# A change to a kernel

A Trainium2 kernel in raw Bass. Each change is traced through the code before it is run; then its result is given, and at the end why.

## The inputs

From the reference program:

~~~python
kernel_name = 'mk_adj_preln_d2_adj_r2_6b5831'
~~~

The reference program's inputs, by name, type and shape:

~~~text
x: float32 [128, 128, 256]
adj: int32 [128, 128, 128]
L0_gnn_W: float32 [256, 256]
L0_gnn_a: float32 [512, 1]
L1_gnn_attn_w: float32 [3, 512]
L1_gnn_attn_b: float32 [3]
L1_gnn_W1: float32 [3, 256, 1024]
L1_gnn_b1: float32 [3, 1024]
L1_gnn_W2: float32 [3, 1024, 256]
L1_gnn_b2: float32 [3, 256]
L1_gnn_g1: float32 [3, 256]
L1_gnn_beta1: float32 [3, 256]
L1_gnn_g2: float32 [3, 256]
L1_gnn_beta2: float32 [3, 256]
~~~

## The kernel

This version passes the check below. Parts that the changes do not touch are left out, as marked.

~~~python
from contextlib import ExitStack
import concourse.bass as bass
from concourse import mybir
F32 = mybir.dt.float32
F32R = mybir.dt.float32r
BF16 = mybir.dt.bfloat16
I32 = mybir.dt.int32
ALU = mybir.AluOpType
ACT = mybir.ActivationFunctionType
P = 128
D = 256
G = 4
B = 128
NG = B // G
L = 3
HID = 4 * D
MC = HID // P
DC = D // P
TOPK_ROUNDS = 2
EPS = 1e-5
SLOPE = 0.2
OFF = -2.0 ** 100
RISE = 4.0
FIRST_STEADY, LAST_STEADY = 5, NG - 6
class At:
    def __init__(self, i, a, b):
        self.i, self.a, self.b = i, a, b
    def __mod__(self, c):
        assert c == 2 and self.a % 2 == 0
        return self.b % 2
    def __add__(self, c):
        return At(self.i, self.a, self.b + c)
    def __sub__(self, c):
        return self + (-c)
    def __mul__(self, c):
        return At(self.i, self.a * c, self.b * c)
    def value(self):
        return self.i * self.a + self.b
def peeled(i, n):
    return isinstance(i, int) and i == n
def value(n):
    return n.value() if isinstance(n, At) else n
def here(k):
    return isinstance(k, At) or 0 <= k < NG
UNITS = sorted(((k, l) for k in range(NG) for l in range(L)), key=lambda u: L * u[0] + (L + 1) * u[1])
def seq(k, l):
    if isinstance(k, At):
        return k * L + ((L + 1) * l - L)
    return UNITS.index((k, l))
def earlier(k, l):
    return 0 if peeled(k, 0) else seq(k - 1, l) + 1
def before_last(k, l):
    return seq(k, l) - 1 if isinstance(k, At) else max(seq(k, l) - 1, 0)
def ht_at(k, l):
    return k % 2 if isinstance(k, At) else (seq(k, l) + 1) % 2
def a_at(k, l, m):
    return ((L + 1) * l * MC + m) % 3 if isinstance(k, At) else (seq(k, l) * MC + m) % 3
def ready(k, l):
    return k + 1 if l == 0 else k * 2 + 2
def chunks_before(k, l, m):
    c = seq(k, l) * MC + m
    return c - 2 if isinstance(k, At) else max(c - 2, 0)
def some(n):
    return isinstance(n, At) or n > 0
def settle(eng, held, n):
    if isinstance(n, At):
        eng.sem_inc(held, 1)
def build_program(nc, x, adj, W0, a0, attn_w, attn_b, W1, b1, W2, b2, g1, be1, g2, be2, out):
    ctx = ExitStack()
    with ctx:
        def sb(name, shape, dt=F32):
            return ctx.enter_context(nc.sbuf_tensor(name, [P] + shape, dt))
        def bank(name):
            return ctx.enter_context(nc.psum_tensor(name, [P, 512], F32))
        def sem(name):
            return ctx.enter_context(nc.semaphore(name))
        def flat(ap):
            return ap.rearrange("p a n -> p (a n)")
        w1_hi = sb("w1_hi", [L, DC, HID], F32R)
        w1_lo = sb("w1_lo", [L, DC, HID], F32R)
        w2_hi = sb("w2_hi", [L, MC, D], F32R)
        w2_lo = sb("w2_lo", [L, MC, D], F32R)
# ... lines 83 to 95 left out
        ident = sb("ident", [P])
        minus_half, minus_one, eps_col = (sb(n, [G]) for n in ("minus_half", "minus_one", "eps_col"))
        X = sb("X", [L, G, D])
        H = sb("H", [L, G, D])
        ht_hi = sb("ht_hi", [2, DC, G * P], F32R)
        ht_lo = sb("ht_lo", [2, DC, G * P], F32R)
        A = sb("A", [3, G * P])
# ... lines 103 to 105 left out
        U = sb("U", [G, P])
# ... lines 107 to 121 left out
        def stats_of(name):
            return dict(six=sb(name + "_six", [G, 6]), mv=sb(name + "_mv", [G, 2]), ve=sb(name + "_ve", [G]),
                        nm=sb(name + "_nm", [G]), rstd=sb(name + "_rstd", [G]), nmr=sb(name + "_nmr", [G]))
# ... lines 125 to 127 left out
        nmax, den, rden = (sb("a_" + n, [G]) for n in ("nmax", "den", "rden"))
        e0 = sb("e0", [2, G])
        znmax, zden, zrden = (sb("z_" + n, [G]) for n in ("nmax", "den", "rden"))
        top = sb("top", [TOPK_ROUNDS, G, 8])
        w0_stage = el[:]
        w1_stage = X[:, 1:3].rearrange("p l g d -> p (l g d)").rearrange("p (c n) -> p c n", c=DC)
        w2_stage = H[:, 1:3].rearrange("p l g d -> p (l g d)").rearrange("p (c n) -> p c n", c=MC)
        b2_row = A[:].rearrange("p a n -> p (a n)")[:, 0:L * D]
        a0_row = U[:].rearrange("p g m -> p (g m)").rearrange("p (j d) -> p j d", j=2)
        ps_mm = [bank("ps_mm0"), bank("ps_mm1")]
        ps_ff = [bank("ps_ff0"), bank("ps_ff1")]
        ps_s, ps_ag, ps_ht, ps_0 = bank("ps_s"), bank("ps_ag"), bank("ps_ht"), bank("ps_0")
        mask_park = nc.dram_tensor("mask_park", [NG, P, G * P], BF16, kind="Internal").ap()
        s = {}
        for name in (
            "cols_in", "rows_in", "wij_in", "w0_in", "w0_hi_made", "w0_split", "a0_in", "wa_summed", "wa_turned", "wa_made", "w1_hi_made", "bb_made", "w1_biased", "b1_made", "w1_split", "w2_hi_made", "w2_split",
            "const_made", "ident_zero", "hold_vector", "hold_sync", "hold_pool",
            "adj_in", "mask_parked", "mask_made", "adj_sum", "x1_out", "out_added",
            "xst_six", "xst_mv", "xst_ve", "xst_rstd", "xst_nmr", "x_norm",
            "e0_made", "e0_turned", "z_leaky", "z_masked", "z_maxed", "z_exped",
            "z_rden_made", "z_top1", "z_rest", "z_top2", "z_kept", "z_turned", "pt0_made", "z_mixed", "mix_hi_made", "mix_split", "z_agg",
            "z_out_made", "elu_exped", "elu_plus", "elu_minus", "x1_made",
            "rst_six", "rst_mv", "rst_ve", "rst_rstd", "rst_nmr",
            "sij_made", "sib_made", "sj_turned", "scores_leaky", "masked", "maxed", "exped", "rden_made", "p_turned", "pt_made",
            "agg_made", "y1_made",
# ... lines 153 to 168 left out
        LOW_ON_VECTOR = [1, 3, 5, 7]
        LOW_ON_GPSIMD = [m for m in range(MC) if m not in LOW_ON_VECTOR]
        def row(ap, n):
            return ap.rearrange("(o n) -> o n", o=1).to_broadcast([P, n])
        def schedule(opening, iteration, closing, eng):
            opening()
            for i in range(FIRST_STEADY, LAST_STEADY + 1):
                iteration(i)
            closing()
        block = ctx.enter_context(nc.Block())
        @block.sync
        def _(sp):
            def load_w1(l):
                if l:
                    sp.wait_ge(s["w1_split"], l)
                sp.dma_start(w1_stage, W1[l].rearrange("(c p) n -> p c n", p=P)).then_inc(s_w1[l], 16)
            def load_w2(l):
                if l:
                    sp.wait_ge(s["w2_split"], l)
                sp.dma_start(w2_stage, W2[l].rearrange("(c p) n -> p c n", p=P)).then_inc(s_w2[l], 16)
            def load_a0():
                sp.dma_start(a0_row, row(a0.rearrange("n o -> (n o)"), 2 * D).rearrange("p (j d) -> p j d", j=2)).then_inc(s["a0_in"], 16)
            def load_w0():
                sp.dma_start(w0_stage, W0.rearrange("(c p) n -> p c n", p=P)).then_inc(s["w0_in"], 16)
            def load_wij():
                sp.dma_start(wij_row[:].rearrange("p a b c -> p (a b c)"), row(attn_w.rearrange("l n -> (l n)"), L * 2 * D)).then_inc(s["wij_in"], 16)
                sp.dma_start(b_att[:], row(attn_b, L)).then_inc(s["wij_in"], 16)
            def load_rows():
                for dst, src in ((flat(g1_row[:]), g1), (flat(bb_row[:]), be1), (b2_row, b2), (flat(g2_row[:]), g2), (flat(be2_row[:]), be2)):
                    sp.dma_start(dst, row(src.rearrange("l n -> (l n)"), L * D)).then_inc(s["rows_in"], 16)
            def load_cols():
                with nc.allow_non_contiguous_dma(reason="three short columns, once"):
                    sp.dma_start(g1_col[:], g1.rearrange("l (c p) -> p l c", p=P)).then_inc(s["cols_in"], 16)
                    sp.dma_start(be1_col[:], be1.rearrange("l (c p) -> p l c", p=P)).then_inc(s["cols_in"], 16)
                    sp.dma_start(b1_col[:], b1.rearrange("l (c p) -> p l c", p=P)).then_inc(s["cols_in"], 16)
            def load_x(k):
                if not here(k):
                    return
                if not (peeled(k, 0) or peeled(k, 1)):
                    sp.wait_ge(s["elu_plus"], value(k * 2 - 2))
                    settle(sp, s["hold_sync"], k * 2 - 2)
                sp.dma_start(xr[:, k % 2], x_g[value(k)]).then_inc(s_xin[k % 2], 16)
            def load_adj(k):
                if not here(k):
                    return
                if not peeled(k, 0):
                    sp.wait_ge(s["mask_made"], value(k * 2))
                    settle(sp, s["hold_sync"], k * 2)
                sp.dma_start(adj_sb[:], adj_g[value(k)]).then_inc(s["adj_in"], 16)
            def park_mask(k):
                if not here(k):
                    return
                sp.wait_ge(s["mask_made"], value(k * 2 + 2))
                settle(sp, s["hold_sync"], k * 2 + 2)
                sp.dma_start(mask_park[value(k)], mask_out[:].rearrange("p g m -> p (g m)")).then_inc(s["mask_parked"], 16)
            def store_x1(k):
                if not here(k):
                    return
                sp.wait_ge(s["x1_made"], value(k * 2 + 2))
                settle(sp, s["hold_sync"], k * 2 + 2)
                sp.dma_start(out_g[value(k)], x1[:]).then_inc(s["x1_out"], 16)
            def load_mask(k, l):
                if not here(k):
                    return
                sp.wait_ge(s["mask_parked"], value(k * 16 + 16))
                settle(sp, s["hold_sync"], k * 16 + 16)
                if not peeled(k, 0):
                    sp.wait_ge(s["masked"], value(seq(k - 1, l) + 1))
                    settle(sp, s["hold_sync"], seq(k - 1, l) + 1)
                sp.dma_start(mask_in[:, l].rearrange("p g m -> p (g m)"), mask_park[value(k)]).then_inc(s_mask[l], 16)
            def opening():
                load_x(0)
                load_adj(0)
                load_w0()
                load_a0()
                load_w1(0)
                load_w2(0)
                load_wij()
                load_cols()
                load_x(1)
                load_rows()
                load_w1(1)
                load_adj(1)
                park_mask(0)
                load_mask(0, 0)
                park_mask(1)
                load_w1(2)
                load_w2(1)
                load_mask(0, 1)
                load_x(2)
                store_x1(0)
                load_adj(2)
                load_w2(2)
                store_x1(1)
                load_mask(1, 0)
                load_x(3)
                park_mask(2)
                load_adj(3)
                load_mask(2, 0)
                load_mask(1, 1)
                park_mask(3)
                load_adj(4)
                load_mask(0, 2)
                store_x1(2)
                load_x(4)
                load_mask(2, 1)
                park_mask(4)
                load_adj(5)
                load_x(5)
                load_mask(3, 0)
                park_mask(5)
                store_x1(3)
                load_mask(1, 2)
                store_x1(4)
                load_adj(6)
                load_mask(4, 0)
                load_adj(7)
                load_mask(3, 1)
                load_mask(5, 0)
                load_x(6)
                load_mask(4, 1)
                load_mask(2, 2)
                load_mask(3, 2)
                park_mask(6)
                store_x1(5)
                load_x(7)
                load_x(8)
            def iteration(i):
                load_mask(i + 1, 0)
                load_adj(i + 3)
                load_mask(i, 1)
                load_mask(i - 1, 2)
                park_mask(i + 2)
                store_x1(i + 1)
                load_x(i + 4)
# ... lines 304 to 333 left out
        def _(pool):
            pool.memset(ident[:], 0.0).then_inc(s["ident_zero"], 1)
            pool.wait_ge(s["ident_zero"], 1)
            pool.affine_select(out=ident[:], in_=ident[:], compare_op=ALU.not_equal, fill=1.0, base=0,
                               pattern=[[-1, P]], channel_multiplier=1).then_inc(s["const_made"], 1)
            pool.memset(minus_half[:], -0.5).then_inc(s["const_made"], 1)
            pool.memset(minus_one[:], -1.0).then_inc(s["const_made"], 1)
# ... lines 341 to 352 left out
            def x_coefs(k):
                if not here(k):
                    return
                if peeled(k, 0):
                    pool.wait_ge(s["const_made"], 4)
                coefs("x", k, s["x_norm"])
            def r_coefs(k):
                if not here(k):
                    return
                coefs("r", k, s_x[0])
            def h_coefs(k, l):
                if not here(k):
                    return
                coefs("h", seq(k, l), s["h_norm"])
            def y_coefs(k, l):
                if not here(k):
                    return
                coefs("y", seq(k, l), s["y_norm"])
# ... lines 371 to 385 left out
            def h_bias(k, l, half):
                if not here(k):
                    return
                two = slice(2 * half, 2 * half + 2)
                if peeled(k, 0) and l == 0:
                    pool.wait_ge(s["bb_made"], 1)
                pool.wait_ge(s_scaled[l], value(k * 2 + half + 1))
                pool.tensor_tensor(H[:, l, two], H[:, l, two], bb_row[:, l:l + 1, :].to_broadcast([P, 2, D]),
                                   ALU.add).then_inc(s_res[l], 1)
            def a_low(k, l, m):
                if not here(k):
                    return
                at, free = a_at(k, l, m), chunks_before(k, l, m)
                pool.wait_ge(s["a_hi_made"], value(seq(k, l) * MC + m + 1))
                if some(free):
                    pool.wait_ge(s["mm2_made"], value(free))
                pool.tensor_tensor(a_lo[:, at], A[:, at], a_hi[:, at].bitcast(F32), ALU.subtract).then_inc(s["a_lo_gpsimd"], 1)
            def y_scale(k, l, half):
                if not here(k):
                    return
                two = slice(2 * half, 2 * half + 2)
                pool.wait_ge(s["y_norm"], value(seq(k, l) + 1))
                pool.tensor_tensor(H[:, l, two], H[:, l, two], g2_row[:, l:l + 1, :].to_broadcast([P, 2, D]),
                                   ALU.mult).then_inc(s_yscaled[l], 1)
# ... lines 410 to 424 left out
            def add_out(k):
                if not here(k):
                    return
                pool.wait_ge(s["y_final"], value(k * 2 + 2))
                settle(pool, s["hold_pool"], k)
                pool.wait_ge(s["x1_out"], value(k * 16 + 16))
                settle(pool, s["hold_pool"], k)
                pool.dma_start(out_g[value(k)], H[:, L - 1], accum_op=ALU.add).then_inc(s["out_added"], 16)
# ... lines 433 to 932 left out
        def _(act):
            def w1_high(l):
                act.wait_ge(s_w1[l], 16)
                if l == 0:
                    act.wait_ge(s["cols_in"], 16 * 3)
                for d in range(DC):
                    last = act.activation(w1_hi[:, l, d], w1_stage[:, d], ACT.Identity, scale=g1_col[:, l, d:d + 1])
                last.then_inc(s["w1_hi_made"], 1)
            def w2_high(l):
                act.wait_ge(s_w2[l], 16)
                act.activation(w2_hi[:, l], w2_stage, ACT.Copy).then_inc(s["w2_hi_made"], 1)
            def gelu(k, l, m):
                if not here(k):
                    return
                c, free = seq(k, l) * MC + m, chunks_before(k, l, m)
                if peeled(k, 0) and m == 0:
                    act.wait_ge(s["b1_made"], l + 1)
                    act.wait_ge(s["bb_made"], 1)
                act.wait_ge(s["mm1_made"], value(c + 1))
                if some(free):
                    act.wait_ge(s["mm2_made"], value(free))
                act.activation(A[:, a_at(k, l, m)], ps_mm[m % 2][:], ACT.Gelu,
                               bias=b1_col[:, l, m:m + 1]).then_inc(s["gelu_made"], 1)
            def a_high(k, l, m):
                if not here(k):
                    return
                c, at = seq(k, l) * MC + m, a_at(k, l, m)
                act.wait_ge(s["gelu_made"], value(c + 1))
                act.activation(a_hi[:, at], A[:, at], ACT.Copy).then_inc(s["a_hi_made"], 1)
            def norm(name, n, dst, src, func, done):
                st = stats[name]
                act.wait_ge(s[name + "st_nmr"], value(n + 1))
                for g in range(G):
                    last = act.activation(dst(g), src(g), func, bias=st["nmr"][:, g:g + 1], scale=st["rstd"][:, g:g + 1])
                last.then_inc(done, 1)
            def y_norm(k, l):
                if not here(k):
                    return
                norm("y", seq(k, l), lambda g: H[:, l, g], lambda g: H[:, l, g], ACT.Identity, s["y_norm"])
            def h_norm(k, l):
                if not here(k):
                    return
                norm("h", seq(k, l), lambda g: X[:, l, g], lambda g: X[:, l, g], ACT.Identity, s["h_norm"])
            def r_norm(k):
                if not here(k):
                    return
                if not peeled(k, 0):
                    act.wait_ge(s["h_turned"], value(earlier(k, 0) * 2))
                    act.wait_ge(s_scaled[0], value(k * 2))
                norm("r", k, lambda g: X[:, 0, g], lambda g: x1[:, g], ACT.Relu, s_x[0])
            def x0_norm(k):
                if not here(k):
                    return
                if some(k):
                    act.wait_ge(s["z_mixed"], value(k * 2))
                norm("x", k, lambda g: hn0[:, g], lambda g: xr[:, k % 2, g], ACT.Relu, s["x_norm"])
# ... lines 989 to 1009 left out
            def p_copy(k, l):
                if not here(k):
                    return
                n = seq(k, l)
                act.wait_ge(s["p_turned"], value(n + 1))
                if some(n):
                    act.wait_ge(s["agg_made"], value(n * 2))
                act.activation(pt[:], ps_s[:], ACT.Copy).then_inc(s["pt_made"], 1)
            def ht_high(k, l, d):
                if not here(k):
                    return
                act.wait_ge(s["h_turned"], value(seq(k, l) * 2 + d + 1))
                if some(before_last(k, l)):
                    act.wait_ge(s["mm1_made"], value(before_last(k, l) * MC))
                act.activation(ht_hi[:, ht_at(k, l), d], ps_ht[:], ACT.Copy).then_inc(s["ht_hi_made"], 1)
            def w0_high():
                act.wait_ge(s["w0_in"], 16)
                act.activation(w0_hi[:], w0_stage, ACT.Copy).then_inc(s["w0_hi_made"], 1)
            def wa_copy():
                act.wait_ge(s["wa_turned"], 1)
                act.activation(wa_row[:, 0], ps_0[:, 0:D], ACT.Copy, scale=RISE)
                act.activation(wa_row[:, 1], ps_0[:, D:2 * D], ACT.Copy).then_inc(s["wa_made"], 1)
            def mix_high(k, half):
                if not here(k):
                    return
                n = k * 2 + half
                act.wait_ge(s["z_mixed"], value(n + 1))
                if some(n):
                    act.wait_ge(s["z_agg"], value(n))
                act.activation(flat(mix_hi[:]), ps_0[:], ACT.Copy).then_inc(s["mix_hi_made"], 1)
            def z_leaky(k):
                if not here(k):
                    return
                act.wait_ge(s["e0_turned"], value(k + 1))
                if some(k):
                    act.wait_ge(s["z_turned"], value(k))
                for g in range(G):
                    last = act.activation(U0[:, g], ps_0[:, g * P:(g + 1) * P], ACT.Relu, bias=e0[:, 0, g:g + 1], scale=RISE)
                last.then_inc(s["z_leaky"], 1)
            def z_exps(k):
                if not here(k):
                    return
                act.wait_ge(s["z_maxed"], value(k + 1))
                if some(k):
                    act.wait_ge(s["z_rden_made"], value(k))
                for g in range(G):
                    last = act.activation(U0[:, g], U0[:, g], ACT.Exp, bias=znmax[:, g:g + 1], scale=-1.0, accum_out=zden[:, g:g + 1])
                last.then_inc(s["z_exped"], 1)
            def z_copy(k):
                if not here(k):
                    return
                act.wait_ge(s["z_turned"], value(k + 1))
                if some(k):
                    act.wait_ge(s["z_mixed"], value(k * 2))
                act.activation(pt0, ps_0[:], ACT.Copy).then_inc(s["pt0_made"], 1)
            def elu_exp(k, half):
                if not here(k):
                    return
                n, two = k * 2 + half, slice(2 * half, 2 * half + 2)
                act.wait_ge(s["z_out_made"], value(n + 1))
                if some(n):
                    act.wait_ge(s["x1_made"], value(n))
                act.activation(flat(el[:]), flat(x1[:, two]), ACT.Exp).then_inc(s["elu_exped"], 1)
            def opening():
                x0_norm(0)
                wa_copy()
                z_leaky(0)
                w0_high()
                z_exps(0)
                w1_high(0)
                z_copy(0)
                w2_high(0)
                mix_high(0, 0)
                elu_exp(0, 0)
                mix_high(0, 1)
                x0_norm(1)
                elu_exp(0, 1)
                z_leaky(1)
                w1_high(1)
                r_norm(0)
                z_exps(1)
                leaky(0, 0)
                exps(0, 0)
                p_copy(0, 0)
                z_copy(1)
                mix_high(1, 0)
                w2_high(1)
                h_norm(0, 0)
                ht_high(0, 0, 0)
                mix_high(1, 1)
                elu_exp(1, 0)
                ht_high(0, 0, 1)
                x0_norm(2)
                gelu(0, 0, 0)
                a_high(0, 0, 0)
                gelu(0, 0, 1)
                a_high(0, 0, 1)
                gelu(0, 0, 2)
                a_high(0, 0, 2)
                elu_exp(1, 1)
                w1_high(2)
                gelu(0, 0, 3)
                gelu(0, 0, 4)
                a_high(0, 0, 3)
                a_high(0, 0, 4)
                w2_high(2)
                gelu(0, 0, 5)
                a_high(0, 0, 5)
                gelu(0, 0, 6)
                a_high(0, 0, 6)
                gelu(0, 0, 7)
                a_high(0, 0, 7)
                r_norm(1)
                z_leaky(2)
                leaky(1, 0)
                exps(1, 0)
# ... lines 1126 to 1943 left out
        def _(dve):
            stt, tt, ts = dve.scalar_tensor_tensor, dve.tensor_tensor, dve.tensor_scalar
            def w1_low(l):
                dve.wait_ge(s["w1_hi_made"], l + 1)
                dve.wait_ge(s["w1_biased"], l + 1)
                for d in range(DC):
                    last = stt(out=w1_lo[:, l, d], in0=w1_stage[:, d], scalar=g1_col[:, l, d:d + 1],
                               in1=w1_hi[:, l, d].bitcast(F32), op0=ALU.mult, op1=ALU.subtract)
                last.then_inc(s["w1_split"], 1)
            def w2_low(l):
                dve.wait_ge(s["w2_hi_made"], l + 1)
                tt(w2_lo[:, l], w2_stage, w2_hi[:, l].bitcast(F32), ALU.subtract).then_inc(s["w2_split"], 1)
            def bias_rows():
                dve.wait_ge(s["rows_in"], 16 * 5)
                tt(flat(bb_row[:]), flat(bb_row[:]), b2_row, ALU.add).then_inc(s["bb_made"], 1)
            def bias_cols(l):
                dve.wait_ge(s["w1_biased"], l + 1)
                tt(b1_col[:, l], b1_col[:, l], ps_ff[1 - l % 2][:, l * MC:(l + 1) * MC], ALU.add).then_inc(s["b1_made"], 1)
            def moments(name, n, src):
                st, short = stats[name], name + "st_"
                if some(n):
# ... lines 1965 to 1974 left out
            def x_moments(k):
                if not here(k):
                    return
                dve.wait_ge(s_xin[k % 2], value((k - k % 2) * 8 + 16))
                moments("x", k, lambda g: xr[:, k % 2, g])
            def r_moments(k):
                if not here(k):
                    return
                dve.wait_ge(s["x1_made"], value(k * 2 + 2))
                moments("r", k, lambda g: x1[:, g])
            def masks(k):
                if not here(k):
                    return
                dve.wait_ge(s["adj_in"], value(k * 16 + 16))
                if peeled(k, 0):
                    dve.wait_ge(s["const_made"], 4)
                else:
                    dve.wait_ge(s["z_masked"], value(k))
                    dve.wait_ge(s["mask_parked"], value(k * 16))
                ts(mask0[:], adj_sb[:], 0.0, OFF, ALU.is_le, ALU.mult).then_inc(s["mask_made"], 1)
                tt(adj_sb[:], adj_sb[:], ident[:].rearrange("p (o m) -> p o m", o=1).to_broadcast([P, G, P]),
                   ALU.add).then_inc(s["adj_sum"], 1)
                dve.wait_ge(s["adj_sum"], value(k + 1))
                ts(mask_out[:], adj_sb[:], 0.0, OFF, ALU.is_le, ALU.mult).then_inc(s["mask_made"], 1)
            def w0_low():
                dve.wait_ge(s["w0_hi_made"], 1)
                tt(w0_lo[:], w0_stage, w0_hi[:].bitcast(F32), ALU.subtract).then_inc(s["w0_split"], 1)
            def wa_sums():
                dve.wait_ge(s["w0_in"], 16)
                dve.wait_ge(s["a0_in"], 16)
                for j in range(2):
                    for c in range(DC):
                        last = dve.tensor_tensor_reduce(
                            out=junk0[j][:, c].bitcast(BF16), in0=w0_stage[:, c], in1=a0_row[:, j], scale=1.0, scalar=0.0,
                            op0=ALU.mult, op1=ALU.add, accum_out=wa_col[:, j, c:c + 1])
                last.then_inc(s["wa_summed"], 1)
            def e0_scores(k):
                if not here(k):
                    return
                if peeled(k, 0):
                    dve.wait_ge(s["wa_made"], 1)
                dve.wait_ge(s["x_norm"], value(k + 1))
                settle(dve, s["hold_vector"], k + 1)
                if some(k):
                    dve.wait_ge(s["z_leaky"], value(k))
                settle(dve, s["hold_vector"], k)
                for g in range(G):
                    for j in range(2):
                        last = dve.tensor_tensor_reduce(
                            out=junk0[j][:, g].bitcast(BF16), in0=hn0[:, g], in1=wa_row[:, j], scale=1.0, scalar=0.0,
                            op0=ALU.mult, op1=ALU.add, accum_out=e0[:, j, g:g + 1])
                last.then_inc(s["e0_made"], 1)
            def z_mask(k):
                if not here(k):
                    return
                dve.wait_ge(s["z_leaky"], value(k + 1))
                dve.wait_ge(s["mask_made"], value(k * 2 + 1))
                tt(flat(U0[:]), flat(U0[:]), flat(mask0[:]), ALU.add).then_inc(s["z_masked"], 1)
            def z_max(k):
                if not here(k):
                    return
                dve.wait_ge(s["z_masked"], value(k + 1))
                settle(dve, s["hold_vector"], k + 1)
                for g in range(G):
                    last = dve.tensor_tensor_reduce(out=U0[:, g], in0=ps_0[:, g * P:(g + 1) * P], in1=U0[:, g], scale=-SLOPE,
                                                    scalar=3e38, op0=ALU.add, op1=ALU.min, accum_out=znmax[:, g:g + 1])
                last.then_inc(s["z_maxed"], 1)
            def z_recip(k):
                if not here(k):
                    return
                dve.wait_ge(s["z_exped"], value(k + 1))
                dve.reciprocal(zrden[:], zden[:]).then_inc(s["z_rden_made"], 1)
# ... lines 2047 to 2071 left out
            def mix_low(k, half):
                if not here(k):
                    return
                dve.wait_ge(s["mix_hi_made"], value(k * 2 + half + 1))
                tt(flat(mix_lo[:]), ps_0[:], flat(mix_hi[:]).bitcast(F32), ALU.subtract).then_inc(s["mix_split"], 1)
            def z_out(k, half):
                if not here(k):
                    return
                n = k * 2 + half
                dve.wait_ge(s["z_rden_made"], value(k + 1))
                dve.wait_ge(s["z_agg"], value(n + 1))
                if some(k):
                    dve.wait_ge(s["x1_out"], value(k * 16))
                    dve.wait_ge(s_x[0], value(k))
                for g in range(2):
                    j = 2 * half + g
                    last = ts(x1[:, j], ps_0[:, g * D:(g + 1) * D], zrden[:, j:j + 1], None, ALU.mult)
                last.then_inc(s["z_out_made"], 1)
            def elu(k, half):
                if not here(k):
                    return
                n, two = k * 2 + half, slice(2 * half, 2 * half + 2)
                dve.wait_ge(s["elu_exped"], value(n + 1))
                stt(out=flat(x1[:, two]), in0=flat(x1[:, two]), scalar=0.0, in1=flat(xr[:, k % 2, two]),
                    op0=ALU.max, op1=ALU.add).then_inc(s["elu_plus"], 1)
                ts(flat(el[:]), flat(el[:]), 1.0, -1.0, ALU.min, ALU.add).then_inc(s["elu_minus"], 1)
                dve.wait_ge(s["elu_plus"], value(n + 1))
                dve.wait_ge(s["elu_minus"], value(n + 1))
                tt(flat(x1[:, two]), flat(x1[:, two]), flat(el[:]), ALU.add).then_inc(s["x1_made"], 1)
            def node_scores(k, l):
                if not here(k):
                    return
                n = seq(k, l)
                if peeled(k, 0) and l == 0:
                    dve.wait_ge(s["wij_in"], 16 * 2)
                dve.wait_ge(s_x[l], value(ready(k, l)))
                settle(dve, s["hold_vector"], ready(k, l))
# ... lines 2109 to 2116 left out
            def scores_mask(k, l):
                if not here(k):
                    return
                n = seq(k, l)
                dve.wait_ge(s["scores_leaky"], value(n + 1))
                dve.wait_ge(s_mask[l], value(k * 16 + 16))
                tt(flat(U[:]), flat(U[:]), flat(mask_in[:, l]), ALU.add).then_inc(s["masked"], 1)
            def scores_max(k, l):
                if not here(k):
# ... lines 2126 to 2133 left out
            def recip(k, l):
                if not here(k):
                    return
                n = seq(k, l)
                dve.wait_ge(s["exped"], value(n + 1))
                if some(n):
                    dve.wait_ge(s["y1_made"], value(n * 2))
                dve.reciprocal(rden[:], den[:]).then_inc(s["rden_made"], 1)
            def y1_sum(k, l, half):
# ... lines 2143 to 2147 left out
                for g in range(2):
                    j = 2 * half + g
                    last = stt(out=X[:, l, j], in0=ps_ag[:, g * D:(g + 1) * D], scalar=rden[:, j:j + 1], in1=X[:, l, j],
                               op0=ALU.mult, op1=ALU.add)
                last.then_inc(s["y1_made"], 1)
            def y1_moments(k, l):
                if not here(k):
                    return
                n = seq(k, l)
                dve.wait_ge(s["y1_made"], value(n * 2 + 2))
                moments("h", n, lambda g: X[:, l, g])
            def ht_low(k, l, d):
                if not here(k):
                    return
                n = seq(k, l) * 2 + d
                dve.wait_ge(s["ht_hi_made"], value(n + 1))
                tt(ht_lo[:, ht_at(k, l), d], ps_ht[:], ht_hi[:, ht_at(k, l), d].bitcast(F32), ALU.subtract).then_inc(s["ht_split"], 1)
            def a_low(k, l, m):
                if not here(k):
                    return
                at, free = a_at(k, l, m), chunks_before(k, l, m)
                dve.wait_ge(s["a_hi_made"], value(seq(k, l) * MC + m + 1))
                if some(free):
                    dve.wait_ge(s["mm2_made"], value(free))
                tt(a_lo[:, at], A[:, at], a_hi[:, at].bitcast(F32), ALU.subtract).then_inc(s["a_lo_vector"], 1)
            def y_sum(k, l):
                if not here(k):
# ... lines 2175 to 2182 left out
            def y_moments(k, l):
                if not here(k):
                    return
                n = seq(k, l)
                dve.wait_ge(s["y_made"], value(n + 1))
                moments("y", n, lambda g: H[:, l, g])
            def opening():
# ... lines 2190 to 2195 left out
                z_topk(0)
                w1_low(0)
                w0_low()
                bias_cols(0)
                z_recip(0)
                mix_low(0, 0)
                x_moments(1)
                bias_rows()
                z_out(0, 0)
                w2_low(0)
                mix_low(0, 1)
                masks(1)
                elu(0, 0)
                e0_scores(1)
                z_out(0, 1)
                elu(0, 1)
                r_moments(0)
                z_mask(1)
                z_max(1)
# ... lines 2215 to 2223 left out
                y1_moments(0, 0)
                mix_low(1, 0)
                z_recip(1)
                x_moments(2)
                z_out(1, 0)
                bias_cols(2)
                ht_low(0, 0, 0)
                mix_low(1, 1)
                ht_low(0, 0, 1)
                w2_low(1)
                elu(1, 0)
                z_out(1, 1)
                a_low(0, 0, 1)
                masks(2)
                elu(1, 1)
                w1_low(2)
                a_low(0, 0, 3)
                r_moments(1)
                w2_low(2)
                a_low(0, 0, 5)
                e0_scores(2)
                a_low(0, 0, 7)
                node_scores(1, 0)
                y_sum(0, 0)
                scores_mask(1, 0)
                scores_max(1, 0)
                z_mask(2)
                z_max(2)
# ... lines 2252 to 2854 left out
        def _(pe):
            pe.wait_ge(s["const_made"], 4)
            def mm1(k, l, m):
                if not here(k):
                    return
                c = seq(k, l) * MC + m
                if m == 0:
                    pe.wait_ge(s["ht_split"], value(seq(k, l) * 2 + 2))
                    if peeled(k, 0):
                        pe.wait_ge(s["w1_split"], l + 1)
                if some(c - 1):
                    pe.wait_ge(s["gelu_made"], value(c - 1))
                for d in range(DC):
                    cols = slice(m * P, (m + 1) * P)
                    pe.matmul(ps_mm[m % 2][:], w1_hi[:, l, d, cols], ht_hi[:, ht_at(k, l), d], start=(d == 0), stop=False)
                    pe.matmul(ps_mm[m % 2][:], w1_lo[:, l, d, cols], ht_hi[:, ht_at(k, l), d], start=False, stop=False)
                    last = pe.matmul(ps_mm[m % 2][:], w1_hi[:, l, d, cols], ht_lo[:, ht_at(k, l), d], start=False, stop=(d == DC - 1))
                last.then_inc(s["mm1_made"], 1)
            def mm2(k, l, m):
                if not here(k):
                    return
                n, at = seq(k, l), a_at(k, l, m)
                if m == 0:
                    if peeled(k, 0):
                        pe.wait_ge(s["w2_split"], l + 1)
                    if peeled(k, 0) and l == 0:
                        pe.wait_ge(s["b1_made"], L)
                    if some(n):
                        pe.wait_ge(s["y_made"], value(n))
                if m in LOW_ON_VECTOR:
                    pe.wait_ge(s["a_lo_vector"], value(n * len(LOW_ON_VECTOR) + LOW_ON_VECTOR.index(m) + 1))
                else:
                    pe.wait_ge(s["a_lo_gpsimd"], value(n * len(LOW_ON_GPSIMD) + LOW_ON_GPSIMD.index(m) + 1))
                for g in range(G):
                    out_g, cols = ps_ff[g // 2][:, g % 2 * D:(g % 2 + 1) * D], slice(g * P, (g + 1) * P)
                    first, final = m == 0 and g % 2 == 0, m == MC - 1 and g % 2 == 1
                    pe.matmul(out_g, a_hi[:, at, cols], w2_hi[:, l, m], start=first, stop=False, skip_group_check=True)
                    pe.matmul(out_g, a_hi[:, at, cols], w2_lo[:, l, m], start=False, stop=False, skip_group_check=True)
                    last = pe.matmul(out_g, a_lo[:, at, cols], w2_hi[:, l, m], start=False, stop=final, skip_group_check=True)
                last.then_inc(s["mm2_made"], 1)
            def turn_sj(k, l):
                if not here(k):
                    return
                n = seq(k, l)
                pe.wait_ge(s["sij_made"], value(n + 1))
                if some(n):
                    pe.wait_ge(s["pt_made"], value(n))
                for g in range(G):
                    last = pe.matmul(ps_s[:, g * P:(g + 1) * P], sij[:, l, 1, g:g + 1].to_broadcast([P, P]), ident[:], is_transpose=True,
                                     start=(g == 0), stop=(g == G - 1), skip_group_check=True)
                last.then_inc(s["sj_turned"], 1)
            def turn_p(k, l):
                if not here(k):
                    return
                n = seq(k, l)
                pe.wait_ge(s["exped"], value(n + 1))
                for g in range(G):
                    last = pe.transpose(ps_s[:, g * P:(g + 1) * P], U[:, g], ident[:])
                last.then_inc(s["p_turned"], 1)
            def agg(k, l, half):
                if not here(k):
                    return
                n = seq(k, l)
                pe.wait_ge(s["pt_made"], value(n + 1))
                if some(n * 2 + half):
                    pe.wait_ge(s["y1_made"], value(n * 2 + half))
                for g in range(2):
                    j = 2 * half + g
                    last = pe.matmul(ps_ag[:, g * D:(g + 1) * D], pt[:, j * P:(j + 1) * P], X[:, l, j],
                                     start=(g == 0), stop=(g == 1), skip_group_check=True)
                last.then_inc(s["agg_made"], 1)
            def turn_h(k, l, d):
                if not here(k):
                    return
                n = seq(k, l) * 2 + d
                pe.wait_ge(s["h_norm"], value(seq(k, l) + 1))
                if some(n):
                    pe.wait_ge(s["ht_split"], value(n))
                for g in range(G):
                    last = pe.transpose(ps_ht[:, g * P:(g + 1) * P], X[:, l, g, d * P:(d + 1) * P], ident[:])
                last.then_inc(s["h_turned"], 1)
            def w1_bias(l):
                pe.wait_ge(s_w1[l], 16)
                if l == 0:
                    pe.wait_ge(s["cols_in"], 16 * 3)
                if l > 1:
                    pe.wait_ge(s["b1_made"], l - 1)
                for m in range(MC):
                    for d in range(DC):
                        last = pe.matmul(ps_ff[1 - l % 2][:, l * MC + m:l * MC + m + 1], w1_stage[:, d, m * P:(m + 1) * P],
                                         be1_col[:, l, d:d + 1], start=(m == 0 and d == 0),
                                         stop=(m == MC - 1 and d == DC - 1), skip_group_check=True)
                last.then_inc(s["w1_biased"], 1)
            def turn_wa():
                pe.wait_ge(s["wa_summed"], 1)
                for j in range(2):
                    for c in range(DC):
                        last = pe.transpose(ps_0[:, j * D + c * P:j * D + (c + 1) * P], wa_col[:, j, c:c + 1].to_broadcast([P, P]), ident[:])
                last.then_inc(s["wa_turned"], 1)
            def turn_e0(k):
                if not here(k):
                    return
                pe.wait_ge(s["e0_made"], value(k + 1))
                if some(k):
                    pe.wait_ge(s["z_out_made"], value(k * 2))
                for g in range(G):
                    last = pe.matmul(ps_0[:, g * P:(g + 1) * P], e0[:, 1, g:g + 1].to_broadcast([P, P]), ident[:], is_transpose=True,
                                     start=(g == 0), stop=(g == G - 1), skip_group_check=True)
                last.then_inc(s["e0_turned"], 1)
            def turn_z(k):
                if not here(k):
                    return
                pe.wait_ge(s["z_kept"], value(k + 1))
                for g in range(G):
                    last = pe.transpose(ps_0[:, g * P:(g + 1) * P], U0[:, g], ident[:])
                last.then_inc(s["z_turned"], 1)
            def z_mix(k, half):
                if not here(k):
                    return
                n = k * 2 + half
                pe.wait_ge(s["pt0_made"], value(k + 1))
                if some(n):
                    pe.wait_ge(s["z_out_made"], value(n))
                for c in range(DC):
                    for g in range(2):
                        j = 2 * half + g
                        last = pe.matmul(ps_0[:, (2 * c + g) * P:(2 * c + g + 1) * P], hn0[:, j, c * P:(c + 1) * P], pt0[:, j * P:(j + 1) * P],
                                         start=(c == 0 and g == 0), stop=(c == DC - 1 and g == 1), skip_group_check=True)
                last.then_inc(s["z_mixed"], 1)
            def z_agg(k, half):
                if not here(k):
                    return
                if peeled(k, 0) and half == 0:
                    pe.wait_ge(s["w0_split"], 1)
                pe.wait_ge(s["mix_split"], value(k * 2 + half + 1))
                for g in range(2):
                    out_g, rows = ps_0[:, g * D:(g + 1) * D], slice(g * P, (g + 1) * P)
                    for c in range(DC):
                        pe.matmul(out_g, mix_hi[:, c, rows], w0_hi[:, c], start=(g == 0 and c == 0), stop=False, skip_group_check=True)
                        pe.matmul(out_g, mix_hi[:, c, rows], w0_lo[:, c], start=False, stop=False, skip_group_check=True)
                        last = pe.matmul(out_g, mix_lo[:, c, rows], w0_hi[:, c], start=False, stop=(g == 1 and c == DC - 1),
                                         skip_group_check=True)
                last.then_inc(s["z_agg"], 1)
            def opening():
                turn_wa()
                turn_e0(0)
                w1_bias(0)
                turn_z(0)
                z_mix(0, 0)
                z_agg(0, 0)
                z_mix(0, 1)
                z_agg(0, 1)
                turn_e0(1)
                w1_bias(1)
                turn_sj(0, 0)
                turn_p(0, 0)
                agg(0, 0, 0)
                turn_z(1)
                agg(0, 0, 1)
                z_mix(1, 0)
                w1_bias(2)
                z_agg(1, 0)
                turn_h(0, 0, 0)
                z_mix(1, 1)
                turn_h(0, 0, 1)
                z_agg(1, 1)
                mm1(0, 0, 0)
                mm1(0, 0, 1)
                mm1(0, 0, 2)
                mm1(0, 0, 3)
                mm2(0, 0, 0)
                mm2(0, 0, 1)
                mm1(0, 0, 4)
                mm2(0, 0, 2)
                mm1(0, 0, 5)
                mm1(0, 0, 6)
                mm2(0, 0, 3)
                mm1(0, 0, 7)
                mm2(0, 0, 4)
                mm2(0, 0, 5)
                mm2(0, 0, 6)
                mm2(0, 0, 7)
                turn_e0(2)
                turn_sj(1, 0)
                turn_p(1, 0)
                agg(1, 0, 0)
# ... lines 3041 to 3797 left out
_INS = ["x", "adj", "L0_gnn_W", "L0_gnn_a", "L1_gnn_attn_w", "L1_gnn_attn_b", "L1_gnn_W1", "L1_gnn_b1",
        "L1_gnn_W2", "L1_gnn_b2", "L1_gnn_g1", "L1_gnn_beta1", "L1_gnn_g2", "L1_gnn_beta2"]
def kernel(**inputs):
# ... lines 3801 to 3806 left out
    for name in _INS:
        a = np.ascontiguousarray(inputs[name])
        arrays["in_" + name] = a
        args.append(nc.dram_tensor("in_" + name, a.shape, mb.dt.from_np(a.dtype), kind="ExternalInput").ap())
    args.append(nc.dram_tensor("out_0", (B, P, D), F32, kind="ExternalOutput").ap())
# ... lines 3812 to 3815 left out
~~~

## The check

Each version is built for the chip and then run in the instruction-level simulator with its race detector on. The run must end, and the outputs must be finite and agree with the reference within bounds. A version can fail by a data race, a semaphore race, a deadlock, NaN or inf, wrong values, a read of memory that it has not written, or a refusal by the build. The simulator fills memory that was never written with NaN and refuses most reads of bytes that still belong to an earlier tile.

## Change 1, to the kernel above

~~~diff
--- before.py
+++ after.py
@@ -134,13 +134,17 @@
         w2_stage = H[:, 1:3].rearrange("p l g d -> p (l g d)").rearrange("p (c n) -> p c n", c=MC)
         b2_row = A[:].rearrange("p a n -> p (a n)")[:, 0:L * D]
         a0_row = U[:].rearrange("p g m -> p (g m)").rearrange("p (j d) -> p j d", j=2)
+        neg_ident = ht_hi[:, 0, 0, 0:P]
+        w2_flat = [w2_stage.rearrange("p c n -> p (c n)"), [flat(w2_hi[:, l]) for l in range(L)], [flat(w2_lo[:, l]) for l in range(L)]]
         ps_mm = [bank("ps_mm0"), bank("ps_mm1")]
         ps_ff = [bank("ps_ff0"), bank("ps_ff1")]
         ps_s, ps_ag, ps_ht, ps_0 = bank("ps_s"), bank("ps_ag"), bank("ps_ht"), bank("ps_0")
+        def w2_bank(l, q):
+            return (ps_ag, ps_ht)[q % 2] if l == 0 else (ps_s, ps_ag)[q % 2]
         mask_park = nc.dram_tensor("mask_park", [NG, P, G * P], BF16, kind="Internal").ap()
         s = {}
         for name in (
-            "cols_in", "rows_in", "wij_in", "w0_in", "w0_hi_made", "w0_split", "a0_in", "wa_summed", "wa_turned", "wa_made", "w1_hi_made", "bb_made", "w1_biased", "b1_made", "w1_split", "w2_hi_made", "w2_split",
+            "cols_in", "rows_in", "wij_in", "w0_in", "w0_hi_made", "w0_split", "a0_in", "wa_summed", "wa_turned", "wa_made", "w1_hi_made", "bb_made", "w1_biased", "b1_made", "neg_made", "w2_diffed", "w1_split", "w2_hi_made", "w2_split",
             "const_made", "ident_zero", "hold_vector", "hold_sync", "hold_pool",
             "adj_in", "mask_parked", "mask_made", "adj_sum", "x1_out", "out_added",
             "xst_six", "xst_mv", "xst_ve", "xst_rstd", "xst_nmr", "x_norm",
@@ -184,7 +188,7 @@
                 sp.dma_start(w1_stage, W1[l].rearrange("(c p) n -> p c n", p=P)).then_inc(s_w1[l], 16)
             def load_w2(l):
                 if l:
-                    sp.wait_ge(s["w2_split"], l)
+                    sp.wait_ge(s["w2_split"], 4 * l)
                 sp.dma_start(w2_stage, W2[l].rearrange("(c p) n -> p c n", p=P)).then_inc(s_w2[l], 16)
             def load_a0():
                 sp.dma_start(a0_row, row(a0.rearrange("n o -> (n o)"), 2 * D).rearrange("p (j d) -> p j d", j=2)).then_inc(s["a0_in"], 16)
@@ -1019,6 +1023,8 @@
                 if not here(k):
                     return
                 act.wait_ge(s["h_turned"], value(seq(k, l) * 2 + d + 1))
+                if peeled(k, 1) and l == 0:
+                    act.wait_ge(s["w2_diffed"], 4 * L)
                 if some(before_last(k, l)):
                     act.wait_ge(s["mm1_made"], value(before_last(k, l) * MC))
                 act.activation(ht_hi[:, ht_at(k, l), d], ps_ht[:], ACT.Copy).then_inc(s["ht_hi_made"], 1)
@@ -1070,9 +1076,16 @@
                 if some(n):
                     act.wait_ge(s["x1_made"], value(n))
                 act.activation(flat(el[:]), flat(x1[:, two]), ACT.Exp).then_inc(s["elu_exped"], 1)
+            def neg_ident_copy():
+                act.wait_ge(s["const_made"], 4)
+                act.activation(neg_ident, ident[:], ACT.Copy, scale=-1.0).then_inc(s["neg_made"], 1)
+            def w2_low(l, q):
+                act.wait_ge(s["w2_diffed"], 4 * l + q + 1)
+                act.activation(w2_flat[2][l][:, q * 512:(q + 1) * 512], w2_bank(l, q)[:], ACT.Copy).then_inc(s["w2_split"], 1)
             def opening():
                 x0_norm(0)
                 wa_copy()
+                neg_ident_copy()
                 z_leaky(0)
                 w0_high()
                 z_exps(0)
@@ -1080,6 +1093,10 @@
                 z_copy(0)
                 w2_high(0)
                 mix_high(0, 0)
+                w2_low(0, 0)
+                w2_low(0, 1)
+                w2_low(0, 2)
+                w2_low(0, 3)
                 elu_exp(0, 0)
                 mix_high(0, 1)
                 x0_norm(1)
@@ -1094,6 +1111,10 @@
                 z_copy(1)
                 mix_high(1, 0)
                 w2_high(1)
+                w2_low(1, 0)
+                w2_low(1, 1)
+                w2_low(1, 2)
+                w2_low(1, 3)
                 h_norm(0, 0)
                 ht_high(0, 0, 0)
                 mix_high(1, 1)
@@ -1113,6 +1134,10 @@
                 a_high(0, 0, 3)
                 a_high(0, 0, 4)
                 w2_high(2)
+                w2_low(2, 0)
+                w2_low(2, 1)
+                w2_low(2, 2)
+                w2_low(2, 3)
                 gelu(0, 0, 5)
                 a_high(0, 0, 5)
                 gelu(0, 0, 6)
@@ -1950,9 +1975,6 @@
                     last = stt(out=w1_lo[:, l, d], in0=w1_stage[:, d], scalar=g1_col[:, l, d:d + 1],
                                in1=w1_hi[:, l, d].bitcast(F32), op0=ALU.mult, op1=ALU.subtract)
                 last.then_inc(s["w1_split"], 1)
-            def w2_low(l):
-                dve.wait_ge(s["w2_hi_made"], l + 1)
-                tt(w2_lo[:, l], w2_stage, w2_hi[:, l].bitcast(F32), ALU.subtract).then_inc(s["w2_split"], 1)
             def bias_rows():
                 dve.wait_ge(s["rows_in"], 16 * 5)
                 tt(flat(bb_row[:]), flat(bb_row[:]), b2_row, ALU.add).then_inc(s["bb_made"], 1)
@@ -2202,7 +2224,6 @@
                 x_moments(1)
                 bias_rows()
                 z_out(0, 0)
-                w2_low(0)
                 mix_low(0, 1)
                 masks(1)
                 elu(0, 0)
@@ -2230,7 +2251,6 @@
                 ht_low(0, 0, 0)
                 mix_low(1, 1)
                 ht_low(0, 0, 1)
-                w2_low(1)
                 elu(1, 0)
                 z_out(1, 1)
                 a_low(0, 0, 1)
@@ -2239,7 +2259,6 @@
                 w1_low(2)
                 a_low(0, 0, 3)
                 r_moments(1)
-                w2_low(2)
                 a_low(0, 0, 5)
                 e0_scores(2)
                 a_low(0, 0, 7)
@@ -2876,7 +2895,7 @@
                 n, at = seq(k, l), a_at(k, l, m)
                 if m == 0:
                     if peeled(k, 0):
-                        pe.wait_ge(s["w2_split"], l + 1)
+                        pe.wait_ge(s["w2_split"], 4 * l + 4)
                     if peeled(k, 0) and l == 0:
                         pe.wait_ge(s["b1_made"], L)
                     if some(n):
@@ -2896,6 +2915,8 @@
                 if not here(k):
                     return
                 n = seq(k, l)
+                if peeled(k, 1) and l == 0:
+                    pe.wait_ge(s["w2_split"], 4 * L)
                 pe.wait_ge(s["sij_made"], value(n + 1))
                 if some(n):
                     pe.wait_ge(s["pt_made"], value(n))
@@ -2915,6 +2936,8 @@
                 if not here(k):
                     return
                 n = seq(k, l)
+                if peeled(k, 0) and l == 0 and half == 0:
+                    pe.wait_ge(s["w2_split"], 4)
                 pe.wait_ge(s["pt_made"], value(n + 1))
                 if some(n * 2 + half):
                     pe.wait_ge(s["y1_made"], value(n * 2 + half))
@@ -2995,12 +3018,30 @@
                         last = pe.matmul(out_g, mix_lo[:, c, rows], w0_hi[:, c], start=False, stop=(g == 1 and c == DC - 1),
                                          skip_group_check=True)
                 last.then_inc(s["z_agg"], 1)
+            def w2_diff(l, q):
+                c, cols = 4 * l + q, slice(q * 512, (q + 1) * 512)
+                pe.wait_ge(s["w2_hi_made"], l + 1)
+                if c == 0:
+                    pe.wait_ge(s["neg_made"], 1)
+                if c > 1:
+                    pe.wait_ge(s["w2_split"], c - 1)
+                if c == 4:
+                    pe.wait_ge(s["pt_made"], 1)
+                if c == 5:
+                    pe.wait_ge(s["y1_made"], 2)
+                pe.matmul(w2_bank(l, q)[:], ident[:], w2_flat[0][:, cols], start=True, stop=False)
+                last = pe.matmul(w2_bank(l, q)[:], neg_ident, w2_flat[1][l][:, cols], start=False, stop=True)
+                last.then_inc(s["w2_diffed"], 1)
             def opening():
                 turn_wa()
                 turn_e0(0)
                 w1_bias(0)
                 turn_z(0)
                 z_mix(0, 0)
+                w2_diff(0, 0)
+                w2_diff(0, 1)
+                w2_diff(0, 2)
+                w2_diff(0, 3)
                 z_agg(0, 0)
                 z_mix(0, 1)
                 z_agg(0, 1)
@@ -3014,6 +3055,10 @@
                 z_mix(1, 0)
                 w1_bias(2)
                 z_agg(1, 0)
+                w2_diff(1, 0)
+                w2_diff(1, 1)
+                w2_diff(1, 2)
+                w2_diff(1, 3)
                 turn_h(0, 0, 0)
                 z_mix(1, 1)
                 turn_h(0, 0, 1)
@@ -3028,6 +3073,10 @@
                 mm2(0, 0, 2)
                 mm1(0, 0, 5)
                 mm1(0, 0, 6)
+                w2_diff(2, 0)
+                w2_diff(2, 1)
+                w2_diff(2, 2)
+                w2_diff(2, 3)
                 mm2(0, 0, 3)
                 mm1(0, 0, 7)
                 mm2(0, 0, 4)
~~~

### Trace

1. Hunks in order.
- Names: `neg_ident` aliases `ht_hi[:, 0, 0, 0:P]`. `w2_flat` holds 2-D views of the stage, `w2_hi` and `w2_lo`. `w2_bank` picks `ps_ag`/`ps_ht` for l=0 and `ps_s`/`ps_ag` for l=1,2. Two semaphores are added, `neg_made` and `w2_diffed`.
- SP: `load_w2(l)` waits `w2_split >= 4*l`.
- ACT: `ht_high(1,0,d)` waits `w2_diffed >= 12`; new `neg_ident_copy` and `w2_low(l,q)`, placed after `mix_high(0,0)`, `w2_high(1)` and `w2_high(2)`.
- DVE: `w2_low` and its three calls go.
- PE: `mm2` waits `4*l+4`; `turn_sj(1,0)` waits 12; `agg(0,0,0)` waits 4; new `w2_diff(l,q)`, four calls at each of three places.

2. Shapes. `w2_stage` is `H[:, 1:3]`, 2·4·256 = 2048 floats per partition. `w2_hi[:, l]` is 8·256 = 2048, and the order (c n) flattens identically. Quarters of 512 give columns 0..511, 512..1023, 1024..1535 and 1536..2047, each one full 2 KiB bank of fp32. The Trainium skill (PSUM) limits one matmul output to one bank, and 512 fp32 fits exactly.

3. Operand types. The first matmul has `ident[:]` F32 against the stage F32. The second has `neg_ident` F32R against `w2_hi` F32R. Within each instruction the types agree. The output is an F32 bank, `start=True` then `start=False, stop=True`, so the group covers one bank and closes. ACT reads PSUM and writes SBUF F32R, the same kind of operand as `ht_high`. Nothing illegal appears.

4. Values. Are ident·W2 and −ident·W2_hi the right difference? `out = lhsT.T @ rhs`; ident is symmetric, so row p gives W2[p] − W2_hi[p]. The other 127 terms are zero times finite loaded data. −1 is exact in F32R, and `w2_hi` already holds rounded values. The accumulation is fp32, so the residual is the one DVE formed, then rounded into `w2_lo`, as before.

5. Who writes `neg_ident` before it is read? ACT's `neg_ident_copy` waits `const_made >= 4` (ident selected by Pool) and increments `neg_made`. `w2_diff(0,0)` (c=0) waits `neg_made >= 1`, and later calls follow on PE. Who overwrites it? UNITS keys are 3k+4l: (0,0)=0, (1,0)=3, (0,1)=4, so seq(0,0)=0 uses slot 1 and seq(1,0)=1 uses slot 0. The first write to slot 0 is `ht_high(1,0,0)`, which waits `w2_diffed >= 12`, after the last reader. Closed by that line.

6. Banks, l=0. c=0 writes `ps_ag`, c=1 `ps_ht`; c=2 waits `w2_split >= 1` (ACT has read c=0), c=3 waits 2 (c=1 read). No earlier printed PE call in the opening uses these banks. Next user of `ps_ag` is `agg(0,0,0)`, which waits 4. Next user of `ps_ht` is `turn_h(0,0,0)`, with no new wait of its own: is c=3's read finished? `agg(0,0,0)` stands earlier on PE and already waited for 4, which includes c=3.

7. Banks, l=1. c=4 writes `ps_s` and waits `w2_split >= 3` and `pt_made >= 1`. `p_copy(0,0)` is the last reader of unit 0's `ps_s`; its copy follows `turn_p`, which waits `exped`. c=5 writes `ps_ag` and waits `y1_made >= 2`, both halves of `y1_sum(0,0)`. c=6 waits 5 (c=4 read), c=7 waits 6 (c=5 read).

8. Banks, l=2. c=8 writes `ps_s`, waits 7, so c=6 is read. c=9 writes `ps_ag`, waits 8, c=7 read. c=10 and 11 wait 9 and 10. Then `turn_sj(1,0)` waits 12, and `agg(1,0,0)` comes later on PE. No same-bank overlap between PE and ACT is left; neighbouring quarters run in different banks.

9. Staging buffer. `load_w2(1)` waits `w2_split >= 4`: each split follows its `w2_diffed`, so PE's stage reads are done, and ACT's `w2_high(0)` precedes on ACT. `load_w2(2)` waits 8 likewise. Who first writes H[:, 1:3] as real data? Unit (0,1) needs layer 0's result, hence `mm2(0,0,7)`, which is after `w2_diff(2,3)` on PE; the skill (TensorE) says matmuls start and complete in program order. The removed DVE wait on `w2_hi_made` is thereby not missed: DVE touches that region only through later work behind `mm2_made`.

10. `w2_lo` readers. `mm2(0,0,0)` waits 4, `mm2(0,1,0)` 8, `mm2(0,2,0)` 12, each the full set of that layer's quarters. `w2_hi` is covered too, as a split implies `w2_diffed`, which implies `w2_hi_made`.

11. Deadlock, first group. ACT: `z_copy(0)`, `w2_high(0)`, `mix_high(0,0)`, `w2_low(0,0..3)`. PE: `turn_z(0)`, `z_mix(0,0)`, `w2_diff(0,0..3)`, `z_agg(0,0)`. `mix_high` needs `z_mixed` 1, issued before the diffs. Diff 0 needs `w2_hi_made` 1, before `mix_high`. Diff 2 needs split 1, which needs diffed 1. All go forward. `elu_exp(0,0)` comes after the lows and waits on `z_agg`, after the diffs.

12. Deadlock, second group. ACT: `p_copy(0,0)`, `z_copy(1)`, `mix_high(1,0)`, `w2_high(1)`, lows, `h_norm(0,0)`. PE: `agg(0,0,1)`, `z_mix(1,0)`, `w1_bias(2)`, `z_agg(1,0)`, diffs, `turn_h(0,0,0)`. `z_agg(1,0)` needs `mix_split` 3 from DVE `mix_low(1,0)`, which needs `mix_hi_made` 3, ahead of `w2_high(1)`. DVE `y1_moments(0,0)` stands before `mix_low(1,0)` and waits `y1_made` 2, so both sums are issued by then; c=5 is met. `w2_high(1)` needs `load_w2(1)`, which on SP sits after `load_w1(2)` (`w1_split` 2, after `w1_bias(1)`, earlier on PE). `turn_h` needs `h_norm`, ACT after split 8, which PE has already supplied diffs for. No cycle.

13. Deadlock, third group. ACT: `gelu` 3, 4, `a_high` 3, 4, `w2_high(2)`, lows, `gelu` 5. PE: `mm2(0,0,2)`, `mm1` 5, `mm1` 6, diffs, `mm2(0,0,3)`. `mm1(0,0,6)` waits `gelu_made` 5, i.e. chunks 0..4, all before the lows. `gelu(4)` waits `mm2_made` 2, from `mm2` 0 and 1, before `mm1(0,0,4)`. `mm2(0,0,1)` needs DVE `a_low(0,0,1)`, which follows `z_out(1,1)`; that needs `z_agg(1,1)`, before `mm1`. SP `load_w2(2)` waits split 8 with only `store_x1(0)` and `load_adj(2)` ahead, both satisfied by half-group work of k=0,1. `gelu(5)` waits `mm1_made` 6, already issued. It goes forward.

14. Semaphores. `w2_split` and `w2_diffed` each have one incrementing engine (ACT, PE), in order, with exact counts 12 and 12. `neg_made` has one increment. No wait can be met by a foreign increment.

15. Left-out lines: `leaky`, `scores_max`, `y1_sum`, `h_scale`, `moments`, `z_topk`, `y_sum` and others are unseen; the verdict does not rest on them.

16. Weighing. No fault was followed to a failure. The riskiest new access is PE's write to `ps_s`/`ps_ag` in layer 1 between unit 0 and unit 1, closed by `pe.wait_ge(s["pt_made"], 1)` and `pe.wait_ge(s["y1_made"], 2)`, with `turn_sj(1,0)` waiting 12 on the far side. The forecast is that the version passes.

Verdict before the run: it passes the check (chance of passing: 89 in 100).

### Result

The version passed the check.

## Why change 1 passed

A near version deadlocked:

~~~text
DeadlockException: Deadlock detected!
simulate(): machine quiescent with 7 timeline(s) still parked — deadlock:
  Core 0: ACT waits for PE, PE waits for ACT.
  Core 0: ACT is stuck at I-5986 (EventSemaphore, just before kernel.py:1045): z_mixed (Sem149) is 2 and must be >= 3. PE I-24349 (Matmult, kernel.py:3004) would add 1, but comes 16 instructions after I-24328, where PE is stuck; 61 more instructions would add to it.
  Core 0: PE is stuck at I-24328 (EventSemaphore, just before kernel.py:3032): w2_hi_made (Sem117) is 1 and must be >= 2. ACT I-5989 (Activation, kernel.py:947) would add 1, but comes 2 instructions after I-5986, where ACT is stuck; 1 more instruction would add to it.
[cut]
~~~

From that version to this one:

~~~diff
--- before.py
+++ after.py
@@ -3053,11 +3053,11 @@
                 turn_z(1)
                 agg(0, 0, 1)
+                z_mix(1, 0)
+                w1_bias(2)
+                z_agg(1, 0)
                 w2_diff(1, 0)
                 w2_diff(1, 1)
                 w2_diff(1, 2)
                 w2_diff(1, 3)
-                z_mix(1, 0)
-                w1_bias(2)
-                z_agg(1, 0)
                 turn_h(0, 0, 0)
                 z_mix(1, 1)
~~~

The place most easily broken is the ordering of two in-order streams, PE and ACT, around layer 1's split. On ACT the opening runs `mix_high(1, 0)`, then `w2_high(1)`, then `w2_low(1, 0)`. On PE it runs `z_mix(1, 0)`, `w1_bias(2)`, `z_agg(1, 0)`, then `w2_diff(1, 0)`. `mix_high(1, 0)` has n = 2 and waits `z_mixed` >= 3, which only `z_mix(1, 0)` supplies. `w2_diff(1, 0)` waits `w2_hi_made` >= 2, which `w2_high(1)` supplies. With `z_mix(1, 0)` ahead of the diffs, ACT passes `mix_high(1, 0)` and reaches `w2_high(1)`.

The near version put the four diffs ahead of `z_mix(1, 0)`. Its message shows the cycle: ACT at I-5986 with `z_mixed` 2, needing 3, while PE's I-24349 comes 16 instructions after I-24328; PE at I-24328 with `w2_hi_made` 1, needing 2, while ACT's I-5989 comes 2 instructions after I-5986. The moved lines are the only difference.

The deciding rule comes from the code and the message: an engine parked on a wait never reaches the later increment that its peer needs. The bank reuse is guarded separately by the waits in `w2_diff`, `agg` and `turn_sj`; no printed run removes those.

On a chip. No chip run of this version is shown, and a pass in the simulator leaves that open.

The trace in hindsight. The forecast was right. Step 12 decided it: it placed `mix_high(1,0)` ahead of `w2_high(1)` on ACT and `z_mix(1,0)` ahead of the diffs on PE. Step 11 is false where `elu_exp(0,0)` "waits on `z_agg`": it waits `z_out_made` >= 1, and `z_out(0, 0)` waits `z_agg` >= 1. Step 13 is false in "only `store_x1(0)` and `load_adj(2)` ahead": between `load_w2(1)` and `load_w2(2)` stand four calls, `load_mask(0, 1)` and `load_x(2)` as well. Neither changes the conclusion. Steps 7, 9 and 12 lean partly on left-out lines, among them `y1_sum` and DVE's call of `w1_low(1)`, so step 15 is false in "the verdict does not rest on them". Step 1's three places hold for `w2_low` only; `neg_ident_copy()` stands after `wa_copy()`. The pass settles in the simulator that the three groups run through. Step 16 named bank reuse as riskiest; the near run broke on stream order.

To carry over. When work moves from one engine into a handshake between two in-order engines, write both call orders side by side and check that each wait's increment lies on the peer ahead of any wait that depends back on it.
